# A change to a kernel

A Trainium2 kernel in Tile for eight cores. Each change is traced through the code before it is run; then its result is given, and at the end why.

## The inputs

From the reference program:

~~~python
kernel_name = 'mk_xattn_seq_d2_seqx_r2_ca45b9'
~~~

The reference program's inputs, by name, type and shape, before any split over the cores:

~~~text
x: bfloat16 [8, 512, 512]
ctx_1024: bfloat16 [8, 512, 512]
L0_xattn_Wq: bfloat16 [512, 512]
L0_xattn_Wk: bfloat16 [512, 512]
L0_xattn_Wv: bfloat16 [512, 512]
L1_xattn_gq: bfloat16 [512]
L1_xattn_bq: bfloat16 [512]
L1_xattn_gkv: bfloat16 [512]
L1_xattn_bkv: bfloat16 [512]
L1_xattn_Wq: bfloat16 [512, 512]
L1_xattn_Wkv: bfloat16 [512, 1024]
L1_xattn_Wproj: bfloat16 [512, 512]
L1_xattn_bproj: bfloat16 [512]
L1_xattn_gm: bfloat16 [512]
L1_xattn_bm: bfloat16 [512]
L1_xattn_W1: bfloat16 [512, 2048]
L1_xattn_b1: bfloat16 [2048]
L1_xattn_W2: bfloat16 [2048, 512]
L1_xattn_b2: bfloat16 [512]
~~~

## The kernel

This version passes the check below.

~~~python
import concourse.bass as bass
from concourse import mybir
from concourse.libnrt import (
    PhysicalAddress,
    get_dma_mask_from_physical,
    logical_to_physical_core_id,
)
from concourse.masks import make_identity
BF = mybir.dt.bfloat16
F32 = mybir.dt.float32
I32 = mybir.dt.int32
ACT = mybir.ActivationFunctionType
ALU = mybir.AluOpType
P = 128
D = 512
HID = 2048
SCALE = 32.0 ** -0.5
EPS = 1e-5
RS_MIN = 1e-30
RS_MAX = 1e30
GROUP = [list(range(8))]
def input_shard_spec():
    return {}
def kernel(tc, ins, outs):
    nc = tc.nc
    x, ctx = ins["x"], ins["ctx_1024"]
    w0 = [ins["L0_xattn_Wq"], ins["L0_xattn_Wk"], ins["L0_xattn_Wv"]]
    out = outs[0]
    V, S, T, G = nc.vector, nc.scalar, nc.tensor, nc.gpsimd
    with (
        tc.sbuf_pool(name="const", bufs=1) as cp,
        tc.sbuf_pool(name="work", bufs=1) as wp,
        tc.psum_pool(name="ps_s", bufs=2) as ps_s,
        tc.psum_pool(name="ps_a", bufs=2) as ps_a,
        tc.psum_pool(name="ps_g", bufs=2) as ps_g,
    ):
        ctx0 = cp.tile([P, 4, D], BF, tag="A", name="ctx0")
        c0v = ctx[0].rearrange("(t p) d -> p t d", p=P)
        for t in range(2):
            S.dma_start(ctx0[:, t], c0v[:, t])
        for t in range(2, 4):
            nc.sync.dma_start(ctx0[:, t], c0v[:, t])
        pid = nc.sync.partition_id()
        hf = pid % 2
        g0 = pid // 2
        S.preload_act_table_set("natural_log_exp_and_others")
        w0t = cp.tile([P, 3, D], BF, name="w0t")
        x0h = cp.tile([P, 2, D], BF, name="x0h")
        for i in (1, 0):
            nc.sync.dma_start(w0t[:, i, :], w0[i][bass.ds(g0 * P, P), :])
        nc.sync.dma_start(x0h[:], x[0, bass.ds(hf * 256, 256), :].rearrange("(t p) d -> p t d", p=P))
        nc.sync.dma_start(w0t[:, 2, :], w0[2][bass.ds(g0 * P, P), :])
        yc = cp.tile([P, 4, D], BF, tag="C", name="yc")
        nc.sync.dma_start(yc[:], ctx[bass.ds(pid, 1), :, :].rearrange("a (t p) d -> p (a t) d", p=P))
        wkv = cp.tile([P, 4, 2 * D], BF, name="wkv")
        nc.sync.dma_start(wkv[:], ins["L1_xattn_Wkv"].rearrange("(k p) c -> p k c", p=P))
        xo = cp.tile([P, 4, D], BF, name="xo")
        nc.sync.dma_start(xo[:], x[bass.ds(pid, 1), :, :].rearrange("a (t p) d -> p (a t) d", p=P))
        wq = cp.tile([P, 4, D], BF, name="wq")
        nc.sync.dma_start(wq[:], ins["L1_xattn_Wq"].rearrange("(k p) c -> p k c", p=P))
        wpr = cp.tile([P, 4, D], BF, name="wpr")
        w1 = cp.tile([P, 4, HID], BF, name="w1")
        w2 = cp.tile([P, 16, D], BF, name="w2")
        ident = cp.tile([P, P], BF, name="ident")
        make_identity(nc, ident[:])
        vecs_kv = cp.tile([8, P], BF, name="vecs_kv")
        vecs = cp.tile([32, P], BF, name="vecs")
        order = ["gkv", "bkv", "gq", "bq", "gm", "bm", "b1"]
        for i, n in enumerate(order):
            v = ins["L1_xattn_" + n]
            r = v.shape[0] // P
            dst = vecs_kv[4 * i:4 * i + r, :] if i < 2 else vecs[4 * i - 8:4 * i - 8 + r, :]
            G.dma_start(dst, v.rearrange("(r p) -> r p", p=P))
        bprb = cp.tile([P, D], BF, name="bprb")
        G.dma_start(bprb[:], ins["L1_xattn_bproj"][None, :].to_broadcast([P, D]))
        b2b = cp.tile([P, D], BF, name="b2b")
        G.dma_start(b2b[:], ins["L1_xattn_b2"][None, :].to_broadcast([P, D]))
        epsc = cp.tile([P, 1], F32, name="epsc")
        V.memset(epsc[:], EPS)
        warm = cp.tile([P, D], BF, name="warm")
        V.memset(warm[:], 0.0)
        pw = ps_g.tile([P, D], F32, tag="g", name="pw")
        for i in range(5):
            T.matmul(pw[:], warm[:, 0:P], warm[:], start=True, stop=True)
        v0 = cp.tile([P, 4, 4, 33], BF, name="v0")
        V.memset(v0[:, :, :, 32:33], 1.0)
        v1 = cp.tile([P, 4, 16, 33], BF, name="v1")
        V.memset(v1[:, :, :, 32:33], 1.0)
        cols = cp.tile([P, 40], F32, name="cols")
        ones = cp.tile([P, 1], BF, name="ones")
        V.memset(ones[:], 1.0)
        def col(n, k):
            i = order.index(n) * 4 + k
            return cols[:, i:i + 1]
        def transposes(pt, src, nt, k):
            for t in range(nt):
                T.transpose(pt[:, t, :], src[:, t, k * P:(k + 1) * P], ident[:])
        class Unit:
            def __init__(self, kT, qT, vaug, hbase, dst, oT, rs, nm):
                self.kT, self.qT, self.vaug, self.hbase, self.dst, self.oT, self.nm = kT, qT, vaug, hbase, dst, oT, nm
                self.rs = rs
                self.pbs = {}
                self.av = None
            def scores(self, hp, kp):
                s = ps_s.tile([P, 2, 2, 256], F32, tag="s", name="s" + self.nm)
                for k2 in range(2):
                    kc = kp * 2 + k2
                    for j in range(2):
                        r = 32 * (hp * 2 + j)
                        T.matmul(s[:, j, k2, :], self.kT[r:r + 32, kc * P:(kc + 1) * P], self.qT[r:r + 32, :],
                                 start=True, stop=True, tile_position=(r, 0))
                pb = wp.tile([P, 2, 2, 256], BF, tag="p", name="p" + self.nm, bufs=6)
                S.activation(pb[:], s[:], ACT.Exp, scale=SCALE)
                self.pbs[hp, kp] = pb
            def values(self, hp):
                if self.av is None:
                    self.av = ps_a.tile([P, 2, 4, 33], F32, tag="av", name="av" + self.nm)
                for j in range(2):
                    h = hp * 2 + j
                    for qc in range(2):
                        for kc in range(4):
                            T.matmul(self.av[:, qc, h, :], self.pbs[hp, kc // 2][:, j, kc % 2, qc * P:(qc + 1) * P],
                                     self.vaug[:, kc, self.hbase + h, :], start=kc == 0, stop=kc == 3)
            def normalize(self):
                av = self.av
                rs = self.rs.rearrange("p (q h o) -> p q h o", q=2, o=1)
                V.reciprocal(rs, av[:, :, :, 32:33])
                V.tensor_tensor(self.dst.rearrange("p q (h d) -> p q h d", d=32), av[:, :, :, 0:32],
                                rs.to_broadcast([P, 2, 4, 32]), ALU.mult)
            def to_oT(self):
                pt = ps_a.tile([P, 2, P], BF, tag="av", name="pto")
                transposes(pt, self.dst, 2, 0)
                V.tensor_copy(self.oT, pt[:].rearrange("p t q -> p (t q)"))
        class Norm:
            def __init__(self, n):
                self.n = n
                self.st = wp.tile([P, n, 6], F32, tag="lnst%d" % n, name="st", bufs=2)
                self.mv = wp.tile([P, n, 2], F32, tag="lnmv%d" % n, name="mv", bufs=2)
                self.rstd = wp.tile([P, n], F32, tag="lnrs%d" % n, name="rstd", bufs=2)
            def stats(self, i, src):
                V.bn_stats(self.st[:, i, :], src)
                V.bn_aggr(self.mv[:, i, :], self.st[:, i, :])
            def finish(self, act=False):
                n = self.n
                if act:
                    lv = wp.tile([P, n], F32, tag="lnlv", name="lv", bufs=2)
                    S.activation(lv[:], self.mv[:, :, 1], ACT.Ln, bias=epsc[:])
                    S.activation(self.rstd[:], lv[:], ACT.Exp, scale=-0.5)
                    return
                va = wp.tile([P, n], F32, tag="lnva", name="va")
                V.tensor_scalar(va[:], self.mv[:, :, 1], EPS, None, ALU.add)
                sh = wp.tile([P, n], I32, tag="lnsh", name="sh")
                V.tensor_scalar(sh[:], va[:].bitcast(I32), 1, None, ALU.logical_shift_right)
                yv = wp.tile([P, n], F32, tag="lny", name="yv")
                V.tensor_scalar(yv[:].bitcast(I32), sh[:], -1.0, float(0x5F3759DF), ALU.mult, ALU.add)
                for it in range(3):
                    t1 = wp.tile([P, n], F32, tag="lnt1", name="t1", bufs=2)
                    V.tensor_tensor(t1[:], yv[:], yv[:], ALU.mult)
                    t2 = wp.tile([P, n], F32, tag="lnt2", name="t2", bufs=2)
                    V.scalar_tensor_tensor(t2[:], t1[:], -0.5, va[:], ALU.mult, ALU.mult)
                    ynew = self.rstd if it == 2 else wp.tile([P, n], F32, tag="lnyn", name="ynew", bufs=2)
                    V.scalar_tensor_tensor(ynew[:], t2[:], 1.5, yv[:], ALU.add, ALU.mult)
                    yv = ynew
            def finish_tile(self, i):
                lv = wp.tile([P, 1], F32, tag="lnlv1", name="lv1", bufs=2)
                S.activation(lv[:], self.mv[:, i, 1:2], ACT.Ln, bias=epsc[:])
                S.activation(self.rstd[:, i:i + 1], lv[:], ACT.Exp, scale=-0.5)
            def apply(self, i, dst, src):
                V.tensor_scalar(dst, src, self.mv[:, i, 0:1], self.rstd[:, i:i + 1], ALU.subtract, ALU.mult)
        def scale_shift(eng, dst, src, gname, bname, k):
            if eng is V:
                V.tensor_scalar(dst, src, col(gname, k), col(bname, k), ALU.mult, ALU.add)
            else:
                S.activation(dst, src, ACT.Identity, scale=col(gname, k), bias=col(bname, k))
        def to_features(k2, dst, src, half, gname, bname, nm, engs, pool=ps_g, tag="g"):
            pt = pool.tile([P, 2, 2, P], BF, tag=tag, name="ptf" + nm)
            for kk in range(2):
                for t in range(2):
                    k = 2 * k2 + kk
                    T.transpose(pt[:, kk, t, :], src[:, 2 * half + t, k * P:(k + 1) * P], ident[:])
            for kk in range(2):
                k = 2 * k2 + kk
                scale_shift(engs[kk], dst[:, k, :], pt[:, kk].rearrange("p t q -> p (t q)"), gname, bname, k)
        ET = mybir.EngineType
        manual = tc.manual_schedule(engines={ET.PE, ET.DVE, ET.Activation})
        manual.__enter__()
        ctx0T = cp.tile([P, 4, D], BF, tag="B", name="ctx0T")
        for t in range(4):
            pool, tag = ((ps_g, "g"), (ps_s, "s"))[t % 2]
            pt = pool.tile([P, 4, P], BF, tag=tag, name="pt")
            for k in range(4):
                T.transpose(pt[:, k, :], ctx0[:, t, k * P:(k + 1) * P], ident[:])
            (V.tensor_copy if t % 2 == 0 else S.copy)(ctx0T[:, :, t * P:(t + 1) * P], pt[:])
        w0T = cp.tile([P, 3, 4, P], BF, name="w0T")
        def w0_transpose(i, eng):
            pt = ps_a.tile([P, 4, P], BF, tag="av", name="ptw")
            for k in range(4):
                T.transpose(pt[:, k, :], w0t[:, i, k * P:(k + 1) * P], ident[:])
            eng(w0T[:, i], pt[:])
        w0_transpose(1, V.tensor_copy)
        w0_transpose(0, S.copy)
        x0T = cp.tile([P, 4, 256], BF, name="x0T")
        for k2 in range(2):
            pool, tag = ((ps_g, "g"), (ps_s, "s"))[k2]
            pt = pool.tile([P, 2, 2, P], BF, tag=tag, name="ptx")
            for kk in range(2):
                for t in range(2):
                    T.transpose(pt[:, kk, t, :], x0h[:, t, (2 * k2 + kk) * P:(2 * k2 + kk + 1) * P], ident[:])
            (V.tensor_copy, S.copy)[k2](x0T[:, 2 * k2:2 * k2 + 2, :], pt[:].rearrange("p k t q -> p k (t q)"))
        nkv = Norm(4)
        kT0 = cp.tile([P, D], BF, name="kT0")
        pk = ps_g.tile([P, D], F32, tag="g", name="pk")
        for k in range(4):
            T.matmul(pk[:], w0T[:, 1, k, :], ctx0T[:, k, :], start=k == 0, stop=k == 3)
        V.tensor_copy(kT0[:], pk[:])
        qT0 = cp.tile([P, 256], BF, name="qT0")
        pq = ps_g.tile([P, 256], F32, tag="g", name="pq")
        for k in range(4):
            T.matmul(pq[:], w0T[:, 0, k, :], x0T[:, k, :], start=k == 0, stop=k == 3)
        S.copy(qT0[:], pq[:])
        att = cp.tile([P, 2, P], BF, name="att")
        rs_all = cp.tile([P, 9, 8], F32, name="rs_all")
        u0 = Unit(kT0, qT0, v0, 0, att[:], None, rs_all[:, 8, :], "0")
        w0_transpose(2, V.tensor_copy)
        u0.scores(0, 0)
        u0.scores(0, 1)
        pcol = ps_a.tile([P, 8], BF, tag="av", name="pcol")
        T.transpose(pcol[:], vecs_kv[:], ident[:8, :8])
        V.tensor_copy(cols[:, 0:8], pcol[:])
        nkv.stats(0, yc[:, 0, :])
        nkv.stats(1, yc[:, 1, :])
        nkv.stats(2, yc[:, 2, :])
        pv = ps_g.tile([P, 4, P], F32, tag="g", name="pv")
        def v0_proj(kc):
            for k in range(4):
                T.matmul(pv[:, kc, :], ctx0T[:, k, kc * P:(kc + 1) * P], w0T[:, 2, k, :], start=k == 0, stop=k == 3)
        yn = cp.tile([P, 4, D], BF, tag="Dd", name="yn")
        ynT = cp.tile([P, 4, D], BF, name="ynT")
        def y_features(k, eng):
            pt = ps_g.tile([P, 4, P], BF, tag="g", name="pty")
            transposes(pt, yn, 4, k)
            scale_shift(eng, ynT[:, k, :], pt[:].rearrange("p t q -> p (t q)"), "gkv", "bkv", k)
        v0_proj(0)
        v0_proj(1)
        u0.scores(1, 0)
        v0_proj(2)
        v0_proj(3)
        V.tensor_copy(v0[:, :, :, 0:32], pv[:].rearrange("p c (h d) -> p c h d", d=32))
        nkv.stats(3, yc[:, 3, :])
        u0.scores(1, 1)
        nkv.finish(act=True)
        u0.values(0)
        for t in range(2):
            nkv.apply(t, yn[:, t, :], yc[:, t, :])
        u0.values(1)
        u0.normalize()
        for t in range(2, 4):
            nkv.apply(t, yn[:, t, :], yc[:, t, :])
        for k in range(4):
            y_features(k, (S, V)[k % 2])
        attA = cp.tile([P, 8, 256], BF, name="attA")
        with tc.collective(replica_groups=GROUP, shared_outs=[attA[:]], sems=1) as cc:
            (recv,) = cc.sems
            inc = cc.remote_dma_broadcast_einops(attA[:], att[:].rearrange("p a b -> p (a b)"), remote_sem=recv,
                                                 repeat="R p f -> S p R f")
            cc.wait_inc(recv, inc, acquire=[attA[:]])
        kT = cp.tile([P, 4, D], BF, name="kT")
        def keys(g, eng):
            pk1 = ps_g.tile([P, D], F32, tag="g", name="pk1")
            for k in range(4):
                T.matmul(pk1[:], wkv[:, k, g * P:(g + 1) * P], ynT[:, k, :], start=k == 0, stop=k == 3)
            eng(kT[:, g, :], pk1[:])
        def vals(g, eng):
            pv1 = ps_g.tile([P, 4, P], F32, tag="g", name="pv1")
            for kc in range(4):
                for k in range(4):
                    T.matmul(pv1[:, kc, :], ynT[:, k, kc * P:(kc + 1) * P], wkv[:, k, D + g * P:D + (g + 1) * P],
                             start=k == 0, stop=k == 3)
            eng(v1[:, :, 4 * g:4 * g + 4, 0:32], pv1[:].rearrange("p c (h d) -> p c h d", d=32))
        x1 = cp.tile([P, 4, D], BF, name="x1")
        xn = cp.tile([P, 4, D], BF, name="xn")
        xqT = cp.tile([P, 2, 4, 256], BF, name="xqT")
        qT = cp.tile([P, 2, 4, 256], BF, name="qT")
        av5 = attA[:].rearrange("p (g h) (q d) -> p g h q d", h=2, q=2)
        def residual(half, layer0=None, hook=None):
            n = Norm(2)
            for q in range(2):
                t = 2 * half + q
                if layer0 is None:
                    V.tensor_tensor(x1[:, t, :].rearrange("p (g d) -> p g d", g=4),
                                    xo[:, t, :].rearrange("p (g d) -> p g d", g=4),
                                    av5[:, :, half, q, :], ALU.add)
                else:
                    V.tensor_tensor(x1[:, t, :], xo[:, t, :], layer0[:, t, :], ALU.add)
                n.stats(q, x1[:, t, :])
                if hook:
                    hook(n, q)
            return n
        def queries(half, g):
            pq1 = ps_g.tile([P, 256], F32, tag="g", name="pq1")
            for k in range(4):
                T.matmul(pq1[:], wq[:, k, g * P:(g + 1) * P], xqT[:, half, k, :], start=k == 0, stop=k == 3)
            V.tensor_copy(qT[:, half, g, :], pq1[:])
        def q_features(half, k2, engs):
            to_features(k2, xqT[:, half], xn, half, "gq", "bq", "q", engs)
        keys(0, S.copy)
        nq = residual(0, hook=lambda n, q: (n.finish_tile(q), q == 0 and vals(0, S.copy)))
        keys(1, S.copy)
        pcol2 = ps_g.tile([P, 32], BF, tag="g", name="pcol2")
        T.transpose(pcol2[:], vecs[:], ident[:32, :32])
        V.tensor_copy(cols[:, 8:40], pcol2[:])
        nq.apply(0, xn[:, 0, :], x1[:, 0, :])
        nq.apply(1, xn[:, 1, :], x1[:, 1, :])
        V.tensor_copy(w1[0:1, 0, 0:1], x1[0:1, 1, 0:1])
        V.tensor_copy(w2[0:1, 0, 0:1], x1[0:1, 1, 0:1])
        V.tensor_copy(wpr[0:1, 0, 0:1], x1[0:1, 1, 0:1])
        nc.sync.dma_start(w1[:], ins["L1_xattn_W1"].rearrange("(k p) c -> p k c", p=P))
        nc.sync.dma_start(w2[:], ins["L1_xattn_W2"].rearrange("(k p) c -> p k c", p=P))
        nc.sync.dma_start(wpr[:], ins["L1_xattn_Wproj"].rearrange("(k p) c -> p k c", p=P))
        o = cp.tile([P, 4, D], BF, tag="A", name="o")
        oT = cp.tile([P, 2, 4, 256], BF, name="oT")
        x1b = cp.tile([P, 4, D], BF, name="x1b")
        x2 = cp.tile([P, 4, D], BF, tag="Dd", name="x2")
        x2b = cp.tile([P, 4, D], BF, name="x2b")
        xm = cp.tile([P, 4, D], BF, tag="B", name="xm")
        xmT = cp.tile([P, 2, 4, 256], BF, name="xmT")
        h = cp.tile([P, 2, 16, 256], BF, name="h")
        y = cp.tile([P, 4, D], BF, tag="C", name="y")
        yA = [cp.tile([P, 7, D], BF, name="yA%d" % t) for t in range(4)]
        def proj(half, q):
            t = 2 * half + q
            pp = ps_g.tile([P, D], F32, tag="g", name="pp")
            for g in range(4):
                T.matmul(pp[:], oT[:, half, g, q * P:(q + 1) * P], wpr[:, g, :], start=g == 0, stop=g == 3)
            V.tensor_tensor(x2[:, t, :], pp[:], x1b[:, t, :], ALU.add)
        def add_b2(half, eng=G):
            for t in (2 * half, 2 * half + 1):
                eng.tensor_tensor(x2b[:, t, :], x2[:, t, :], b2b[:], ALU.add)
        def m_features(half, k2):
            pool, tag = (ps_a, "av") if half and k2 else (ps_g, "g")
            to_features(k2, xmT[:, half], xm, half, "gm", "bm", "m", (V, S if half else V), pool, tag)
        def mlp1(half, c):
            if half == 0 or c % 2:
                ph = ps_g.tile([P, 256], F32, tag="g", name="ph")
            else:
                ph = ps_s.tile([P, 256], F32, tag="s", name="phb")
            for k in range(4):
                T.matmul(ph[:], w1[:, k, c * P:(c + 1) * P], xmT[:, half, k, :], start=k == 0, stop=k == 3)
            if half == 0:
                V.tensor_scalar(h[:, 0, c, :], ph[:], col("b1", c), None, ALU.add)
            else:
                S.activation(h[:, 1, c, :], ph[:], ACT.Gelu, bias=col("b1", c))
        def mlp2(half, q, c0=0, c1=D, hook=None):
            t = 2 * half + q
            py = ps_g.tile([P, D], F32, tag="g", name="py")
            for c in range(16):
                T.matmul(py[:, c0:c1], h[:, half, c, q * P:(q + 1) * P], w2[:, c, c0:c1], start=c == 0, stop=c == 15)
                if c == 9 and hook:
                    hook()
            V.tensor_tensor(y[:, t, c0:c1], py[:, c0:c1], x2b[:, t, c0:c1], ALU.add)
        ptq = [ps_g.tile([P, 2, 2, P], BF, tag="g", name="ptq0"), ps_a.tile([P, 2, 2, P], BF, tag="av", name="ptq1")]
        for t in range(2):
            for k in range(4):
                T.transpose(ptq[k // 2][:, k % 2, t, :], xn[:, t, k * P:(k + 1) * P], ident[:])
        for k in range(4):
            scale_shift((V, S)[k % 2], xqT[:, 0, k, :], ptq[k // 2][:, k % 2].rearrange("p t q -> p (t q)"),
                        "gq", "bq", k)
        queries(0, 0)
        fill = {}
        norms = {}
        def at(step, f, *a):
            fill.setdefault(step, []).append((f, a))
        def residual_q1():
            norms["q"] = residual(1)
        def norm_q1():
            n = norms["q"]
            n.finish(act=True)
            n.apply(0, xn[:, 2, :], x1[:, 2, :])
            n.apply(1, xn[:, 3, :], x1[:, 3, :])
        def add_bproj():
            for t in range(4):
                G.tensor_tensor(x1b[:, t, :], x1[:, t, :], bprb[:], ALU.add)
        def norm2_stats(half):
            norms[half] = n = Norm(2)
            for q in range(2):
                n.stats(q, x2[:, 2 * half + q, :])
        def norm2_apply(half, act=False):
            n = norms[half]
            n.finish(act=act)
            for q in range(2):
                n.apply(q, xm[:, 2 * half + q, :], x2[:, 2 * half + q, :])
        at(0, vals, 1, V.tensor_copy)
        at(1, queries, 0, 1)
        at(1, residual_q1)
        at(2, keys, 2, V.tensor_copy)
        at(4, norm_q1)
        at(4, queries, 0, 2)
        at(5, add_bproj)
        at(6, vals, 2, V.tensor_copy)
        at(8, keys, 3, V.tensor_copy)
        at(9, q_features, 1, 0, (V, V))
        at(10, queries, 0, 3)
        at(11, q_features, 1, 1, (V, V))
        at(12, vals, 3, V.tensor_copy)
        at(14, queries, 1, 0)
        at(16, queries, 1, 1)
        at(18, queries, 1, 2)
        at(20, proj, 0, 0)
        at(21, proj, 0, 1)
        at(21, norm2_stats, 0)
        at(23, norm2_apply, 0, True)
        at(23, queries, 1, 3)
        at(25, add_b2, 0)
        at(25, m_features, 0, 0)
        at(25, m_features, 0, 1)
        for c in range(8):
            at(min(26 + c, 31), mlp1, 0, c)
        units = []
        for half in range(2):
            for g in range(4):
                units.append(Unit(kT[:, g, :], qT[:, half, g, :], v1, 4 * g,
                                  o[:, 2 * half:2 * half + 2, g * P:(g + 1) * P], oT[:, half, g, :],
                                  rs_all[:, 4 * half + g, :], "1"))
        for step in range(32):
            u, r = divmod(step, 4)
            units[u].scores(r // 2, r % 2)
            if r == 3:
                units[u].values(0)
            if r == 1 and u:
                units[u - 1].values(1)
                units[u - 1].normalize()
            if r == 3 and u:
                units[u - 1].to_oT()
            for f, a in fill.get(step, []):
                f(*a)
        u = units[7]
        u.values(1)
        u.normalize()
        clip = wp.tile([P, 9, 8], F32, name="clip")
        V.tensor_scalar(clip[:], rs_all[:], RS_MIN, RS_MAX, ALU.max, ALU.min)
        same = wp.tile([P, 9, 8], F32, name="same")
        V.tensor_tensor(same[:], clip[:], rs_all[:], ALU.is_equal)
        count = wp.tile([P, 1], F32, name="count")
        V.tensor_reduce(count[:], same[:].rearrange("p a b -> p (a b)"), mybir.AxisListType.X, ALU.add)
        counts = wp.tile([P, 16], BF, name="counts")
        V.tensor_copy(counts[:], count[:].to_broadcast([P, 16]))
        counts_all = wp.tile([P, 8, 16], BF, name="counts_all")
        with tc.collective(replica_groups=GROUP, shared_outs=[counts_all[:]], sems=1) as cc:
            (recv,) = cc.sems
            inc = cc.remote_dma_broadcast_einops(counts_all[:], counts[:], remote_sem=recv, repeat="R p f -> S p R f")
            cc.wait_inc(recv, inc, acquire=[counts_all[:]])
        for c4 in range(2):
            S.activation(h[:, 0, 4 * c4:4 * c4 + 4, :], h[:, 0, 4 * c4:4 * c4 + 4, :], ACT.Gelu)
        for c in range(8, 12):
            mlp1(0, c)
        u.to_oT()
        S.activation(h[:, 0, 8:12, :], h[:, 0, 8:12, :], ACT.Gelu)
        for c in range(12, 16):
            mlp1(0, c)
        S.activation(h[:, 0, 12:16, :], h[:, 0, 12:16, :], ACT.Gelu)
        proj(1, 0)
        proj(1, 1)
        norm2_stats(1)
        norm2_apply(1)
        add_b2(1)
        def half_features():
            m_features(1, 0)
            m_features(1, 1)
        mlp2(0, 0)
        mlp2(0, 1, hook=half_features)
        for c in range(16):
            mlp1(1, c)
        for q in range(2):
            for c0, c1 in ((0, 256), (256, 512)):
                mlp2(1, q, c0, c1)
        total = ps_a.tile([1, 8], F32, tag="av", name="total")
        T.matmul(total[:], ones[:], counts_all[:, :, 0], start=True, stop=True)
        total_sum = wp.tile([1, 1], F32, name="total_sum")
        V.tensor_reduce(total_sum[:], total[:], mybir.AxisListType.X, ALU.add)
        flag = wp.tile([1, 1], I32, name="flag")
        V.tensor_scalar(flag[:], total_sum[:], float(8 * P * 72), None, ALU.is_lt)
        manual.__exit__(None, None, None)
        pieces = [(0, 0, D), (1, 0, D), (2, 0, 256), (2, 256, D), (3, 0, 256), (3, 256, D)]
        for t, a, b in pieces:
            S.dma_start(out[0, t * P:(t + 1) * P, a:b], y[:, t, a:b])
        with tc.collective(replica_groups=GROUP, shared_outs=[t[:] for t in yA], sems=len(pieces),
                           alternate_barrier_sems=True) as cc:
            for arm in tc.SwitchCoreId([ET.Pool, ET.SP], n=128):
                lg = arm.logical
                rank = lg % 8
                if rank:
                    root = logical_to_physical_core_id(lg - rank, arm.node_id_4, trn_type="TRN2")
                    pa = PhysicalAddress.from_phys(root, node_id=arm.node_id_4)
                    mask = get_dma_mask_from_physical(arm.pa.phys, root)
                    for i, (t, a, b) in enumerate(pieces):
                        cc.remote_dma(yA[t][:, rank - 1, a:b], y[:, t, a:b], remote_sem=cc.sems[i], pid=pa.pnc,
                                      routing_id=pa.rid, dma_engine_mask=mask)
                else:
                    cc.wait_entry_barrier(synchronizes=[t[:] for t in yA])
                    inc = 0
                    for r in range(1, 8):
                        src = logical_to_physical_core_id(lg + r, arm.node_id_4, trn_type="TRN2")
                        inc += bin(get_dma_mask_from_physical(src, arm.pa.phys)).count("1")
                    for i, (t, a, b) in enumerate(pieces):
                        cc.wait_inc(cc.sems[i], inc, acquire=[yA[t][:, :, a:b]])
                        nc.sync.dma_start(out[1:8, t * P:(t + 1) * P, a:b].rearrange("r p d -> p r d"),
                                          yA[t][:, :, a:b])
        def exact_attention(kTg, qTg, vaug, hbase, dst):
            for qc in range(4):
                for hp in range(2):
                    s = ps_s.tile([P, 2, D], F32, tag="s", name="fs")
                    for j in range(2):
                        r = 32 * (2 * hp + j)
                        T.matmul(s[:, j, :], qTg(r, qc), kTg[r:r + 32, :], start=True, stop=True,
                                 tile_position=(r, 0))
                    mx = wp.tile([P, 2], F32, tag="fmx", name="fmx")
                    V.tensor_reduce(mx[:], s[:], mybir.AxisListType.X, ALU.max)
                    nm = wp.tile([P, 2], F32, tag="fnm", name="fnm")
                    V.tensor_scalar(nm[:], mx[:], -SCALE, None, ALU.mult)
                    pb = wp.tile([P, 2, D], BF, tag="p", name="fp", bufs=6)
                    for j in range(2):
                        S.activation(pb[:, j, :], s[:, j, :], ACT.Exp, scale=SCALE, bias=nm[:, j:j + 1])
                    pt = ps_g.tile([P, 2, 4, P], BF, tag="g", name="fpt")
                    for j in range(2):
                        for kc in range(4):
                            T.transpose(pt[:, j, kc, :], pb[:, j, kc * P:(kc + 1) * P], ident[:])
                    pT = wp.tile([P, 2, 4, P], BF, tag="p", name="fpT", bufs=6)
                    V.tensor_copy(pT[:], pt[:])
                    av = ps_a.tile([P, 2, 33], F32, tag="av", name="fav")
                    for j in range(2):
                        for kc in range(4):
                            T.matmul(av[:, j, :], pT[:, j, kc, :], vaug[:, kc, hbase + 2 * hp + j, :],
                                     start=kc == 0, stop=kc == 3)
                    rf = wp.tile([P, 2, 1], F32, tag="frf", name="frf")
                    V.reciprocal(rf[:], av[:, :, 32:33])
                    d0 = (hbase + 2 * hp) * 32
                    V.tensor_tensor(dst[:, qc, d0:d0 + 64].rearrange("p (h d) -> p h d", d=32), av[:, :, 0:32],
                                    rf[:].to_broadcast([P, 2, 32]), ALU.mult)
        unsafe = nc.values_load(flag[0:1, 0:1], engines=(ET.PE, ET.DVE, ET.Activation, ET.SP, ET.Pool), min_val=0,
                                max_val=1)
        with tc.If(unsafe > 0, preferred_fallthrough_block=False):
            hflat = h[:].rearrange("p a c q -> p (a c q)")
            fk = hflat[:, 0:2048].rearrange("p (g n) -> p g n", g=4)
            fq = hflat[:, 2048:4096].rearrange("p (g n) -> p g n", g=4)
            fv = hflat[:, 4096:4096 + 2112].rearrange("p (c h d) -> p c h d", c=4, d=33)
            V.memset(fv[:, :, :, 32:33], 1.0)
            mT = xqT[:].rearrange("p a k q -> p (a k q)").rearrange("p (k n) -> p k n", k=4)
            tT = qT[:].rearrange("p a k q -> p (a k q)").rearrange("p (k n) -> p k n", k=4)
            wT = xmT[:].rearrange("p a k q -> p (a k q)").rearrange("p (k n) -> p k n", k=4)
            def load_transposed(dst, raw, src):
                nc.sync.dma_start(raw[:], src.rearrange("(t p) d -> p t d", p=P))
                for k in range(4):
                    pt = ps_g.tile([P, 4, P], BF, tag="g", name="flt")
                    transposes(pt, raw, 4, k)
                    V.tensor_copy(dst[:, k, :], pt[:].rearrange("p t q -> p (t q)"))
            load_transposed(mT, xn, ctx[0])
            load_transposed(tT, xm, x[0])
            for i, (src, dst) in enumerate(((tT, fq), (mT, fk), (mT, None))):
                load_transposed(wT, xn if i % 2 else xm, w0[i])
                for g in range(4):
                    pp = ps_g.tile([P, D], F32, tag="g", name="fpp")
                    for k in range(4):
                        if dst is None:
                            T.matmul(pp[:], src[:, k, g * P:(g + 1) * P], wT[:, k, :], start=k == 0, stop=k == 3)
                        else:
                            T.matmul(pp[:], wT[:, k, g * P:(g + 1) * P], src[:, k, :], start=k == 0, stop=k == 3)
                    if dst is None:
                        V.tensor_copy(fv[:, g, :, 0:32], pp[:].rearrange("p (h d) -> p h d", d=32))
                    else:
                        V.tensor_copy(dst[:, g, :], pp[:])
            for g in range(4):
                exact_attention(fk[:, g, :], lambda r, qc, g=g: fq[r:r + 32, g, qc * P:(qc + 1) * P], fv, 4 * g, o)
            for half in range(2):
                n = residual(half, o)
                n.finish()
                for q in range(2):
                    t = 2 * half + q
                    n.apply(q, xn[:, t, :], x1[:, t, :])
                    V.tensor_tensor(x1b[:, t, :], x1[:, t, :], bprb[:], ALU.add)
                for k2 in range(2):
                    q_features(half, k2, (V, V))
                for g in range(4):
                    queries(half, g)
            for g in range(4):
                exact_attention(kT[:, g, :],
                                lambda r, qc, g=g: qT[r:r + 32, qc // 2, g, (qc % 2) * P:(qc % 2 + 1) * P], v1, 4 * g, o)
            for half in range(2):
                for g in range(4):
                    pt = ps_a.tile([P, 2, P], BF, tag="av", name="fpo")
                    transposes(pt, o[:, 2 * half:2 * half + 2, :], 2, g)
                    V.tensor_copy(oT[:, half, g, :], pt[:].rearrange("p t q -> p (t q)"))
                for q in range(2):
                    proj(half, q)
                add_b2(half, V)
            for half in range(2):
                norm2_stats(half)
                norm2_apply(half)
                m_features(half, 0)
                m_features(half, 1)
                for c in range(16):
                    mlp1(half, c)
                if half == 0:
                    for c4 in range(4):
                        S.activation(h[:, 0, 4 * c4:4 * c4 + 4, :], h[:, 0, 4 * c4:4 * c4 + 4, :], ACT.Gelu)
                for q in range(2):
                    mlp2(half, q)
            for t in range(4):
                yb = hflat[:, (t % 2) * 4096:(t % 2 + 1) * 4096].rearrange("p (r d) -> p r d", r=8)
                with tc.collective(replica_groups=GROUP, shared_outs=[yb], sems=1) as cc:
                    (recv,) = cc.sems
                    inc = cc.remote_dma_broadcast_einops(yb, y[:, t, :], remote_sem=recv, repeat="R p f -> S p R f")
                    cc.wait_inc(recv, inc, acquire=[yb])
                nc.sync.dma_start(out[:, t * P:(t + 1) * P, :].rearrange("r p d -> p r d"), yb)
~~~

## The check

Each version is built for the chip and then run in the instruction-level simulator with its race detector on. The run must end, and the outputs must be finite and agree with the reference within bounds. A version can fail by a data race, a semaphore race, a deadlock, NaN or inf, wrong values, a read of memory that it has not written, or a refusal by the build. The simulator fills memory that was never written with NaN and refuses most reads of bytes that still belong to an earlier tile. Tile gives a tile its slot at its first write; tiles of one tag take their slots in the order in which the code first writes them, while other ready work may be reordered; a deadlock over slots is found when the kernel is built. The race detector takes semaphore waits and drains, with what follows from them, as order. Queue order serves between TensorE's matmuls and transposes, except in the row-tile case below; on another engine it does not order a compute instruction's write after an earlier compute instruction's read, whatever the distance. It also counts as data races, when nothing orders them, two engines on one PSUM bank and 32-partition quadrant, reads included; two matmuls from different row tiles of one tiling mode into one bank and quadrant; and two Pool instructions in which different Q7 cores both read or both write the same 16 partitions, the cores being counted from each operand's start partition. A wait on an engine's compute instruction covers its earlier compute instructions. Most reads of SBUF or PSUM bytes last written under another tensor's name are refused, padding included.

## Change 1, to the kernel above

~~~diff
--- before.py
+++ after.py
@@ -79,9 +79,11 @@
         V.memset(epsc[:], EPS)
         warm = cp.tile([P, D], BF, name="warm")
         V.memset(warm[:], 0.0)
-        pw = ps_g.tile([P, D], F32, tag="g", name="pw")
-        for i in range(5):
-            T.matmul(pw[:], warm[:, 0:P], warm[:], start=True, stop=True)
+        def keep_warm(n):
+            pw = ps_a.tile([P, D], F32, tag="av", name="pw")
+            for i in range(n):
+                T.matmul(pw[:], warm[:, 0:P], warm[:], start=True, stop=True)
+        keep_warm(5)
         v0 = cp.tile([P, 4, 4, 33], BF, name="v0")
         V.memset(v0[:, :, :, 32:33], 1.0)
         v1 = cp.tile([P, 4, 16, 33], BF, name="v1")
@@ -249,15 +251,16 @@
         nkv.stats(3, yc[:, 3, :])
         u0.scores(1, 1)
         nkv.finish(act=True)
+        keep_warm(3)
         u0.values(0)
-        for t in range(2):
-            nkv.apply(t, yn[:, t, :], yc[:, t, :])
         u0.values(1)
+        keep_warm(4)
         u0.normalize()
-        for t in range(2, 4):
+        for t in range(4):
             nkv.apply(t, yn[:, t, :], yc[:, t, :])
         for k in range(4):
-            y_features(k, (S, V)[k % 2])
+            y_features(k, S)
+            keep_warm(1)
         attA = cp.tile([P, 8, 256], BF, name="attA")
         with tc.collective(replica_groups=GROUP, shared_outs=[attA[:]], sems=1) as cc:
             (recv,) = cc.sems
@@ -265,47 +268,63 @@
                                                  repeat="R p f -> S p R f")
             cc.wait_inc(recv, inc, acquire=[attA[:]])
         kT = cp.tile([P, 4, D], BF, name="kT")
-        def keys(g, eng):
+        def run(steps):
+            for _ in steps:
+                pass
+        def keys_steps(g, eng):
             pk1 = ps_g.tile([P, D], F32, tag="g", name="pk1")
             for k in range(4):
                 T.matmul(pk1[:], wkv[:, k, g * P:(g + 1) * P], ynT[:, k, :], start=k == 0, stop=k == 3)
+                if k < 3:
+                    yield
             eng(kT[:, g, :], pk1[:])
-        def vals(g, eng):
+        def vals_steps(g, eng):
             pv1 = ps_g.tile([P, 4, P], F32, tag="g", name="pv1")
             for kc in range(4):
                 for k in range(4):
                     T.matmul(pv1[:, kc, :], ynT[:, k, kc * P:(kc + 1) * P], wkv[:, k, D + g * P:D + (g + 1) * P],
                              start=k == 0, stop=k == 3)
+                if kc < 3:
+                    yield
             eng(v1[:, :, 4 * g:4 * g + 4, 0:32], pv1[:].rearrange("p c (h d) -> p c h d", d=32))
+        def keys(g, eng):
+            run(keys_steps(g, eng))
+        def vals(g, eng):
+            run(vals_steps(g, eng))
         x1 = cp.tile([P, 4, D], BF, name="x1")
         xn = cp.tile([P, 4, D], BF, name="xn")
         xqT = cp.tile([P, 2, 4, 256], BF, name="xqT")
         qT = cp.tile([P, 2, 4, 256], BF, name="qT")
         av5 = attA[:].rearrange("p (g h) (q d) -> p g h q d", h=2, q=2)
+        def add_layer0(half, q):
+            t = 2 * half + q
+            V.tensor_tensor(x1[:, t, :].rearrange("p (g d) -> p g d", g=4),
+                            xo[:, t, :].rearrange("p (g d) -> p g d", g=4), av5[:, :, half, q, :], ALU.add)
         def residual(half, layer0=None, hook=None):
             n = Norm(2)
             for q in range(2):
                 t = 2 * half + q
                 if layer0 is None:
-                    V.tensor_tensor(x1[:, t, :].rearrange("p (g d) -> p g d", g=4),
-                                    xo[:, t, :].rearrange("p (g d) -> p g d", g=4),
-                                    av5[:, :, half, q, :], ALU.add)
+                    add_layer0(half, q)
                 else:
                     V.tensor_tensor(x1[:, t, :], xo[:, t, :], layer0[:, t, :], ALU.add)
                 n.stats(q, x1[:, t, :])
                 if hook:
                     hook(n, q)
             return n
-        def queries(half, g):
+        def queries_steps(half, g):
             pq1 = ps_g.tile([P, 256], F32, tag="g", name="pq1")
             for k in range(4):
                 T.matmul(pq1[:], wq[:, k, g * P:(g + 1) * P], xqT[:, half, k, :], start=k == 0, stop=k == 3)
+                if k == 1:
+                    yield
             V.tensor_copy(qT[:, half, g, :], pq1[:])
+        def queries(half, g):
+            run(queries_steps(half, g))
         def q_features(half, k2, engs):
             to_features(k2, xqT[:, half], xn, half, "gq", "bq", "q", engs)
         keys(0, S.copy)
         nq = residual(0, hook=lambda n, q: (n.finish_tile(q), q == 0 and vals(0, S.copy)))
-        keys(1, S.copy)
         pcol2 = ps_g.tile([P, 32], BF, tag="g", name="pcol2")
         T.transpose(pcol2[:], vecs[:], ident[:32, :32])
         V.tensor_copy(cols[:, 8:40], pcol2[:])
@@ -327,29 +346,37 @@
         h = cp.tile([P, 2, 16, 256], BF, name="h")
         y = cp.tile([P, 4, D], BF, tag="C", name="y")
         yA = [cp.tile([P, 7, D], BF, name="yA%d" % t) for t in range(4)]
-        def proj(half, q):
+        def proj_steps(half, q):
             t = 2 * half + q
             pp = ps_g.tile([P, D], F32, tag="g", name="pp")
             for g in range(4):
                 T.matmul(pp[:], oT[:, half, g, q * P:(q + 1) * P], wpr[:, g, :], start=g == 0, stop=g == 3)
+                if g < 3:
+                    yield
             V.tensor_tensor(x2[:, t, :], pp[:], x1b[:, t, :], ALU.add)
+        def proj(half, q):
+            run(proj_steps(half, q))
         def add_b2(half, eng=G):
             for t in (2 * half, 2 * half + 1):
                 eng.tensor_tensor(x2b[:, t, :], x2[:, t, :], b2b[:], ALU.add)
         def m_features(half, k2):
             pool, tag = (ps_a, "av") if half and k2 else (ps_g, "g")
             to_features(k2, xmT[:, half], xm, half, "gm", "bm", "m", (V, S if half else V), pool, tag)
-        def mlp1(half, c):
-            if half == 0 or c % 2:
+        def mlp1_steps(half, c, split=False):
+            if split or c % 2:
                 ph = ps_g.tile([P, 256], F32, tag="g", name="ph")
             else:
                 ph = ps_s.tile([P, 256], F32, tag="s", name="phb")
             for k in range(4):
                 T.matmul(ph[:], w1[:, k, c * P:(c + 1) * P], xmT[:, half, k, :], start=k == 0, stop=k == 3)
-            if half == 0:
-                V.tensor_scalar(h[:, 0, c, :], ph[:], col("b1", c), None, ALU.add)
+                if k == 1:
+                    yield
+            if split:
+                V.tensor_scalar(h[:, half, c, :], ph[:], col("b1", c), None, ALU.add)
             else:
-                S.activation(h[:, 1, c, :], ph[:], ACT.Gelu, bias=col("b1", c))
+                S.activation(h[:, half, c, :], ph[:], ACT.Gelu, bias=col("b1", c))
+        def mlp1(half, c):
+            run(mlp1_steps(half, c))
         def mlp2(half, q, c0=0, c1=D, hook=None):
             t = 2 * half + q
             py = ps_g.tile([P, D], F32, tag="g", name="py")
@@ -362,6 +389,7 @@
         for t in range(2):
             for k in range(4):
                 T.transpose(ptq[k // 2][:, k % 2, t, :], xn[:, t, k * P:(k + 1) * P], ident[:])
+        keys(1, S.copy)
         for k in range(4):
             scale_shift((V, S)[k % 2], xqT[:, 0, k, :], ptq[k // 2][:, k % 2].rearrange("p t q -> p (t q)"),
                         "gq", "bq", k)
@@ -370,13 +398,16 @@
         norms = {}
         def at(step, f, *a):
             fill.setdefault(step, []).append((f, a))
-        def residual_q1():
-            norms["q"] = residual(1)
-        def norm_q1():
+        def residual_q1(q):
+            if q == 0:
+                norms["q"] = Norm(2)
             n = norms["q"]
-            n.finish(act=True)
-            n.apply(0, xn[:, 2, :], x1[:, 2, :])
-            n.apply(1, xn[:, 3, :], x1[:, 3, :])
+            add_layer0(1, q)
+            n.stats(q, x1[:, 2 + q, :])
+            n.finish_tile(q)
+        def apply_q1():
+            for q in range(2):
+                norms["q"].apply(q, xn[:, 2 + q, :], x1[:, 2 + q, :])
         def add_bproj():
             for t in range(4):
                 G.tensor_tensor(x1b[:, t, :], x1[:, t, :], bprb[:], ALU.add)
@@ -389,32 +420,40 @@
             n.finish(act=act)
             for q in range(2):
                 n.apply(q, xm[:, 2 * half + q, :], x2[:, 2 * half + q, :])
-        at(0, vals, 1, V.tensor_copy)
-        at(1, queries, 0, 1)
-        at(1, residual_q1)
-        at(2, keys, 2, V.tensor_copy)
-        at(4, norm_q1)
-        at(4, queries, 0, 2)
-        at(5, add_bproj)
-        at(6, vals, 2, V.tensor_copy)
-        at(8, keys, 3, V.tensor_copy)
-        at(9, q_features, 1, 0, (V, V))
-        at(10, queries, 0, 3)
-        at(11, q_features, 1, 1, (V, V))
-        at(12, vals, 3, V.tensor_copy)
-        at(14, queries, 1, 0)
-        at(16, queries, 1, 1)
-        at(18, queries, 1, 2)
-        at(20, proj, 0, 0)
-        at(21, proj, 0, 1)
-        at(21, norm2_stats, 0)
-        at(23, norm2_apply, 0, True)
-        at(23, queries, 1, 3)
+        def features_steps(f, *a):
+            f(*a)
+            return
+            yield
+        at(1, residual_q1, 0)
+        at(3, residual_q1, 1)
+        at(5, apply_q1)
+        at(6, add_bproj)
+        at(23, norm2_stats, 0)
+        at(24, norm2_apply, 0, True)
         at(25, add_b2, 0)
-        at(25, m_features, 0, 0)
-        at(25, m_features, 0, 1)
-        for c in range(8):
-            at(min(26 + c, 31), mlp1, 0, c)
+        split = 4
+        cp_ = V.tensor_copy
+        jobs = [(0, 4, queries_steps, 0, 1), (0, 7, vals_steps, 1, cp_), (0, 8, keys_steps, 2, cp_),
+                (0, 8, queries_steps, 0, 2), (0, 11, vals_steps, 2, cp_), (0, 12, keys_steps, 3, cp_),
+                (0, 12, queries_steps, 0, 3), (7, 15, features_steps, q_features, 1, 0, (V, V)),
+                (7, 15, features_steps, q_features, 1, 1, (V, V)), (0, 15, vals_steps, 3, cp_),
+                (0, 16, queries_steps, 1, 0), (0, 20, queries_steps, 1, 1), (0, 24, queries_steps, 1, 2),
+                (20, 32, proj_steps, 0, 0), (20, 32, proj_steps, 0, 1), (0, 28, queries_steps, 1, 3),
+                (26, 32, features_steps, m_features, 0, 0), (26, 32, features_steps, m_features, 0, 1)]
+        jobs += [(27, 32, mlp1_steps, 0, c, True) for c in range(split)]
+        budget = [0]
+        active = []
+        def filler(step, cols):
+            budget[0] = min(budget[0] + cols, 2048)
+            while jobs and (jobs[0][1] <= step + 1 or (jobs[0][0] <= step and budget[0] >= 512)):
+                if not active:
+                    active.append(jobs[0][2](*jobs[0][3:]))
+                budget[0] -= 512
+                try:
+                    next(active[0])
+                except StopIteration:
+                    active.clear()
+                    jobs.pop(0)
         units = []
         for half in range(2):
             for g in range(4):
@@ -433,6 +472,7 @@
                 units[u - 1].to_oT()
             for f, a in fill.get(step, []):
                 f(*a)
+            filler(step, (1024, 640, 1024, 640)[r])
         u = units[7]
         u.values(1)
         u.normalize()
@@ -449,15 +489,12 @@
             (recv,) = cc.sems
             inc = cc.remote_dma_broadcast_einops(counts_all[:], counts[:], remote_sem=recv, repeat="R p f -> S p R f")
             cc.wait_inc(recv, inc, acquire=[counts_all[:]])
-        for c4 in range(2):
-            S.activation(h[:, 0, 4 * c4:4 * c4 + 4, :], h[:, 0, 4 * c4:4 * c4 + 4, :], ACT.Gelu)
-        for c in range(8, 12):
+        S.activation(h[:, 0, 0:split, :], h[:, 0, 0:split, :], ACT.Gelu)
+        for c in range(split, 10):
             mlp1(0, c)
         u.to_oT()
-        S.activation(h[:, 0, 8:12, :], h[:, 0, 8:12, :], ACT.Gelu)
-        for c in range(12, 16):
+        for c in range(10, 16):
             mlp1(0, c)
-        S.activation(h[:, 0, 12:16, :], h[:, 0, 12:16, :], ACT.Gelu)
         proj(1, 0)
         proj(1, 1)
         norm2_stats(1)
@@ -599,9 +636,6 @@
                 m_features(half, 1)
                 for c in range(16):
                     mlp1(half, c)
-                if half == 0:
-                    for c4 in range(4):
-                        S.activation(h[:, 0, 4 * c4:4 * c4 + 4, :], h[:, 0, 4 * c4:4 * c4 + 4, :], ACT.Gelu)
                 for q in range(2):
                     mlp2(half, q)
             for t in range(4):
~~~

### Trace

1. Hunks in order.
 - `keep_warm(n)` replaces the five start matmuls and moves `pw` from `ps_g` "g" to `ps_a` "av".
 - Layer 0: `keep_warm(3)`, `(4)` and four `(1)`; `nkv.apply` moves after `u0.normalize()`; `y_features` runs on S only.
 - `keys`, `vals`, `queries`, `proj` and `mlp1` become generators holding one PSUM tile across yields; `add_layer0` is split out.
 - `keys(1, S.copy)` moves behind the `ptq` transposes.
 - `residual_q1(q)` and `apply_q1` replace `residual_q1` and `norm_q1`, using `finish_tile`.
 - The `at` table becomes a short table plus `jobs`, run by `filler` with a column budget.
 - `filler` is called at each step's end.
 - The tail has one Gelu over h[:, 0, 0:4], then `mlp1(0, c)` for 4..9 and 10..15; fallback Gelus go.

2. `keep_warm`: `pw` is [128, 512] F32, 2048 bytes, one bank. The "av" slots were 1056 bytes padded to a bank, so banks stay 4 (`ps_s`) + 2 + 2 = 8. Is a slot missing when `pw` (4) is written? `av0` holds one slot, and `pw` (3) in the other has no reader after its matmuls. The slot of `av0` frees at `normalize`, which depends only on earlier PE work. Every matmul has `start=True` and reads `warm`, written by `V.memset(warm[:], 0.0)`. No cycle arises.

3. Layer 0 order: DVE runs `normalize`, then four applies, then PE transposes `yn`. The statistics come from `nkv.stats` and `nkv.finish(act=True)`, issued earlier. `y_features(k, S)` cycles two "g" slots, each freed by its S activation. `pcol` was copied into cols[:, 0:8] earlier, so `gkv` and `bkv` are written.

4. `keys(1)`: "g" tiles in order are `pk1`, `pv1`, `pcol2`, `ptq0`, `pk1`, `pq1`. The second `pk1` takes the slot of `pcol2`, freed by the copy into `cols[:, 8:40]`. `pq1` needs one slot free: that of the second `pk1`, released by the copy of `keys(1)`, or that of `ptq0`, released by the scale shifts k=0 (V) and k=1 (S). On ACT the copy of `keys(1)` precedes them and waits only for PE matmuls already issued. This closes without a cycle.

5. Suspended generators: could another "g" tile interrupt an open group? `active` holds one generator at a time, `features_steps` starts only after the previous one ends, and no `fill` entry allocates PSUM. Scores use `ps_s`; values and `to_oT` use `ps_a`. An open group is alone in its bank, so another `start` does not clear its bits; the Trainium skill's PSUM page confines that clear to the bank and the quadrants written.

6. Does the filler finish its producers before their readers? In units of 128 columns the step adds 8, 5, 8, 5, each `next` costs 4, and the cap is 16. Nexts per job, the ending one included: queries 2, vals 4, keys 4, features 1, proj 4, mlp1 2.
 - Step 0: budget 8, two nexts, `queries(0,1)` done, 0 left.
 - Steps 1 to 3: 1, 2, 1 nexts, `vals(1)` done, 2 left. Its reader is `values(0)` at step 7.
 - Steps 4 to 7: 2, 1, 2, 2 nexts; `keys(2)` and `queries(0,2)` done before step 8, `vals(2)` at 1/4, 0 left.
 - Steps 8 to 10: 2, 1, 2 nexts; `vals(2)` done at step 9, `keys(3)` half, 1 left.
 - Step 11: one by budget, then deadline 12 forces three more: `keys(3)` and `queries(0,3)` done, budget -10.
 - Steps 12, 13: nothing, budget 3.
 - Step 14: 11, deadline 15 forces both `q_features` and `vals(3)`, six nexts, -13.
 - Step 15: -8, deadline 16 forces `queries(1,0)`, -16.
 - Steps 16, 17: nothing, -3. Steps 18, 19: `queries(1,1)` done, 2 left.
 All readers so far are served.

7. Second half of the queue.
 - Step 20: 10, `queries(1,2)` done, 2 left.
 - Step 21: 7, `proj(0,0)` at 1/4, 3 left.
 - Step 22: 11, two nexts, 3/4, 3 left.
 - Step 23: 8, two nexts: `proj(0,0)` ends, `proj(0,1)` at 1/4.
 - Step 24: two, 3/4. Step 25: one, done. Step 26: `queries(1,3)`, before step 28.
 The write `V.tensor_tensor(x2[:, t, :], pp[:], x1b[:, t, :], ALU.add)` is emitted at each proj's end: t=0 in the filler of step 23, t=1 in that of step 25.

8. Who reads `x2` first? `at(23, norm2_stats, 0)` runs `n.stats(q, x2[:, 2 * half + q, :])` for t=0 and t=1. The loop runs `for f, a in fill.get(step, []): f(*a)` before `filler(...)`. So both `bn_stats` at step 23 are emitted before the filler of step 23, and no write of `x2` exists yet in program order. `at(24, norm2_apply, 0, True)` also reads x2[:, 1] before its write at step 25.

9. Could the budget arithmetic be off enough to save it? The proj jobs start no earlier than step 20 and their deadline 32 forces nothing before step 31. With the cap, step 20 starts its loop with at most 16, giving 4 nexts; step 21 gives 1 from 5; step 22 gives 2 from 9. That is at most 7, and two projs need 8. So `x2[:, 1, :]` cannot be written before step 23 on any budget history. `proj(0,0)` misses too with the traced numbers.

10. Could a dependency or older data supply the bytes? Dependencies follow emission order, so a later write becomes a write after that read, not its producer. `x2` has tag "Dd", bufs=1, shared with `yn`; no earlier line writes under the name `x2`. The bytes are likely those of `yn`.

11. Rest, briefly: `residual_q1` writes x1[:, 2] and x1[:, 3] at steps 1 and 3, `apply_q1` at step 5, before `q_features` at step 14; `add_bproj` at 6 follows. `mlp1_steps` with `split` writes raw h for c 0..3, covered by the single Gelu; fallback `mlp1` applies Gelu itself. These hold.

12. Weighing: the slots, groups and other deadlines close. The read of `x2` in `norm2_stats` at step 23 precedes every write of it, on every schedule since DVE order is manual. The forecast is a refused read of unwritten or foreign data, with a hang over the slot a lesser possibility.

Verdict before the run: it reads memory that it has not written, or goes out of bounds (chance of passing: 4 in 100).

### Result

The version read memory that it had not written, or went out of bounds.

~~~text
concourse.bass_interp.WorkerFailure: Worker process crashed during simulation: 1 (exit code 1), 2 (exit code 1), 3 (exit code 1), 4 (exit code 1), 5 (exit code 1), 6 (exit code 1), 7 (exit code 1), 8 (exit code 1)
Worker 1 raised RuntimeError: Attempt to read data for sbuf tensor x2_453 (id: 58) accessed memory that's uninitialized
(The other workers' errors are in this exception's `raised`, and on stderr.)
~~~

## Trying a fix

Steps 7 and 8 found this: the uninitialized `x2_453` is `x2`, read by `norm2_stats` at 23. The deadlines of 32 allow it. Both `proj_steps` jobs must end by step 22, which also serves `norm2_apply` and the equally early `add_b2` at 25; deadline 23 supplies it.

~~~diff
--- before.py
+++ after.py
@@ -439,5 +439,5 @@
                 (7, 15, features_steps, q_features, 1, 1, (V, V)), (0, 15, vals_steps, 3, cp_),
                 (0, 16, queries_steps, 1, 0), (0, 20, queries_steps, 1, 1), (0, 24, queries_steps, 1, 2),
-                (20, 32, proj_steps, 0, 0), (20, 32, proj_steps, 0, 1), (0, 28, queries_steps, 1, 3),
+                (20, 23, proj_steps, 0, 0), (20, 23, proj_steps, 0, 1), (0, 28, queries_steps, 1, 3),
                 (26, 32, features_steps, m_features, 0, 0), (26, 32, features_steps, m_features, 0, 1)]
         jobs += [(27, 32, mlp1_steps, 0, c, True) for c in range(split)]
~~~

`queries(1, 2)` ends at step 20. Step 22 forces the seven remaining `next` calls, so both `x2` writes precede step 23; their budget becomes -17 units. It recovers to 9 at step 26, where `queries(1, 3)` ends before step 28. Features follow at 27 and 28, after `xm` is written, and step 31 forces the rest. No tile is added. The remaining risk is a second fault hidden in the tail or fallback. Chance of passing: 88 in 100.

The patched version passed the check.

The pass confirms that the refused read is gone; the patched version was not run on a chip. The patch cures the fault: both writes of `x2` now come before step 23. It gives up the spread of the projs over several steps: step 22 takes seven `next` calls, and the fillers of steps 23 to 25 take none. Moving the readers and the feature jobs behind the projs would be another place to mend.

## Why change 1 failed

Deciding rule: a dependency runs from an earlier emitted write to a later emitted read, so a read emitted first gets no wait for its producer. The order comes from the code; the refusal comes from the check. Before the change, `at(20, proj, 0, 0)` and `at(21, proj, 0, 1)`, listed ahead of `norm2_stats`, protected these lines. A chip would be harmed too: the statistics come from bytes other than `x2` (not run).

The trace in hindsight. The forecast was right. Steps 7 and 8 decided it, and both hold. The budget recounts as written (1 after step 10, -10 after 11, -13 after 14, -16 after 15, 2 after 20, 3 after 22), and step 9's bound of 7 nexts against 8 holds. The result settles the doubt in step 12: the build finished, so no slot hang came first. The message says uninitialized and names no `yn`, so it speaks against step 10's point that the bytes are those of `yn`. The patched version passed with the slots, the groups and the rest of the queue unchanged, which agrees with steps 2 to 6 and 11.

To carry over. When work moves from a fixed step table into a budgeted queue, count the trip on which each producer ends and compare it with the step at which each reader left in the table is emitted, including which of the two runs first within a step.
